# Transformer layer with gated rotary attention and squared-ReLU feed-forward block

A Trainium2 kernel in raw Bass, and a series of changes to it. Each change is traced through the code, then its result is given.

Each engine runs its own program for two batches. A front projects, rotates and places the first key and query stages and finds the first row maxima; then 16 units (four chunks of 512 queries by four head pairs) each run eight cycles of two key steps, and a tail does the output projection, the normalisations and the feed-forward part. In a unit the scalar engine writes exponentials to a ring of four `probs` slots, the tensor engine multiplies them with the values, gpsimd and the vector engine add them up in `acc`, and a matmul with ones turns the sums into denominators, which the vector engine folds into the gate. Most order comes from counting semaphores that their engine first raises by `PRIME` = 4, so that `done(n)` is n + 4 and waits for earlier uses that never happened pass at once. The sync queue carries most of the loads, the moves of placed rows and the stores.

## The inputs

The reference program's inputs, by name, type and shape:

~~~text
L0_attn_hidden_states: float32 [2, 2048, 256]
L0_attn_Wq: float32 [256, 1024]
L0_attn_Wk: float32 [256, 128]
L0_attn_Wv: float32 [256, 128]
L0_attn_Wo: float32 [512, 256]
L0_ffn_fast_b: float32 [16, 16]
L0_ffn_w_fc: float32 [1024, 256]
L0_ffn_w_proj: float32 [256, 1024]
L0_ffn_u: float32 [1024, 16]
L0_ffn_v: float32 [16, 256]
L0_ffn_gate: float32 []
~~~

## The kernel

This version passes the check below. Parts that the changes do not touch are left out, as marked.

~~~python
from contextlib import ExitStack
import numpy as np
import concourse.bass as bass
from concourse import mybir
F32 = mybir.dt.float32
F32R = mybir.dt.float32r
ALU = mybir.AluOpType
ACT = mybir.ActivationFunctionType
AX_X = mybir.AxisListType.X
P = 128
BATCH, SEQ, HID = 2, 2048, 256
HEADS, KVH, D = 8, 2, 64
ROT = D // 4
FFN, RANK = 1024, 16
EPS = 1e-5
CHUNK = 512
NCH = SEQ // CHUNK
PAIRS = HEADS // 2
UNITS = NCH * PAIRS
STEPS = SEQ // P
HC = HID // P
KEYCH = SEQ // CHUNK
TILES = CHUNK // P
PASSES = TILES * KEYCH
JT = FFN // P
STAGES = NCH + UNITS
RING = 4
SLOTS = 4
LEAD = 4
CYCLES = STEPS // 2
RECIP_CYCLES = (1, 2, 3, 4)
PARTS = len(RECIP_CYCLES)
AHEAD = 3
PRIME = 4
def done(n):
    return n + PRIME
def attention_cycles(eng, emit):
    for unit in range(UNITS):
        for y in range(CYCLES):
            emit(unit // PAIRS, unit % PAIRS, y)
def first(c, p):
    return isinstance(c, int) and c == 0 and p == 0
def exists(c, p, ahead):
    return not (isinstance(c, int) and c == NCH - 1 and p + ahead >= PAIRS)
def layer_kernel(nc, x, xT, wq, wk, wv, wo, fast_bT, w_fc, w_proj, uT, v_lr, gate, tables, ident_in, out):
    ctx = ExitStack()
    with ctx:
        def sb(name, shape, dt=F32):
            return ctx.enter_context(nc.sbuf_tensor(name, shape, dt))
        def ps(name, shape):
            return ctx.enter_context(nc.psum_tensor(name, shape, F32))
        def sem(name):
            return ctx.enter_context(nc.semaphore(name))
# ... lines 54 to 161 left out
        PE_SEMS = [q_ready, v_ready, max_ready, mt_ready, scores_ready, pv_done, den_ready, gate_ready,
# ... lines 163 to 173 left out
        ACT_SEMS = [q_copied, v_copied, *rounded, probs_ready, gate_copied, o_copied,
# ... lines 175 to 189 left out
        DVE_SEMS = [maxed, max8_done, m_copied, sum_b, den_used, recip_done, ln_chain, res_done, sq_split, y2_summed,
# ... lines 191 to 196 left out
        POOL_SEMS = [w_split, sum_a, og_step, squared, *rope_step, *low_done]
# ... lines 198 to 200 left out
        FRONT = [("k", 0, 0), ("q", 0, 1), ("k", 1, 2), ("k", 2, 3), ("k", 3, 0), ("q", 1, 1), ("q", 2, 0)]
        PRO = len(FRONT)
# ... lines 203 to 205 left out
        def behind(p, c):
            slot = (p + 1) % 2
            return slot, sum(f[2] == slot for f in FRONT) + c * (PAIRS // 2) + p // 2
# ... lines 209 to 254 left out
        def add_exponentials(eng, ops, b, c, p, t, hd, summed, after=None):
            n = (b * UNITS + c * PAIRS + p) * STEPS + t
            cols = slice(hd * CHUNK, (hd + 1) * CHUNK)
            if after is not None and t >= 1:
                eng.wait_ge(after, done(n + 1))
            total, part = acc[:, p % 2, cols], probs[:, t % RING, cols]
            if t == 1:
                eng.wait_ge(probs_ready, done(2 * n + hd + 1))
                eng.wait_ge(den_ready, done(b * UNITS + c * PAIRS + p - 1))
                ops.tensor_tensor(total, probs[:, (t - 1) % RING, cols], part, ALU.add).then_inc(summed, 2)
            elif t > 1:
                eng.wait_ge(probs_ready, done(2 * n + hd + 1))
                eng.wait_ge(summed, done(n))
                ops.tensor_tensor(total, total, part, ALU.add).then_inc(summed, 1)
        FRONT_BANKS = [[trio[:, 0, :], trio[:, 1, :], misc, ob[:, :], trio[:, 0, :], ob[:, :], trio[:, 0, :]],
                       [trio[:, 0, :], trio[:, 1, :], sc[:, 0, :], sc[:, 1, :], trio[:, 0, :], ob[:, :], trio[:, 0, :]]]
        V_BANKS = [trio[:, 1, :], misc]
        MAX_PAIRS = [sc[:, 0:2, :], sc[:, 2:4, :]]
# ... lines 273 to 278 left out
        ROTARY_ROWS = slice(0, P, 4)
        block = ctx.enter_context(nc.Block())
        @block.sync
        def _(sp):
# ... lines 283 to 306 left out
            def place_rest(stage, b, targets):
                slot = stage[0]
                sp.wait_ge(low_done[slot], done(uses(stage, b) + 1))
                for part, hd, dst in targets:
                    src = raw_words(part[slot][hd * D:(hd + 1) * D])
                    sp.dma_start(raw_words(dst), src).then_inc(placed[slot], 16)
            def place_max(b, c, p):
                sp.wait_ge(m_copied, done(b * UNITS + c * PAIRS + p + 1))
                sp.dma_start(raw_words(qb[0:1, p % PAIRS, :, :]), raw_words(mrow[:, :])).then_inc(m_placed, 16)
            def step(b):
                def emit(c, p, y):
                    if y == 1 and has_q(c, p):
                        load_tables(behind(p, c), b, c + (p + AHEAD) // PAIRS, ROTARY_ROWS)
                    if y == 3 and first(c, p):
                        place_early(sp, front(6), b, q_early(2))
                        place_rest(front(6), b, q_rest(2))
                    if y == 2 and behind_exists(c, p):
                        place_early(sp, behind(p - 1, c), b, q_early((p - 1 + AHEAD) % PAIRS))
                        place_rest(behind(p - 1, c), b, q_rest((p - 1 + AHEAD) % PAIRS))
                    if y == 2 and has_q(c, p):
                        swap_rows(behind(p, c), PRO + c * PAIRS + p, b)
                    if y == 6 and exists(c, p, 1):
                        place_max(b, c, p + 1)
                return emit
# ... lines 331 to 334 left out
            def front_tables(s, b):
                load_tables(front(s), b, FRONT[s][1] if FRONT[s][0] == "k" else 0,
                            ROTARY_ROWS if FRONT[s][2] < 2 or b == 0 else slice(None))
            def front_swap(s, b):
                swap_rows(front(s), s, b)
            def front_rest(s, b):
                what, n = FRONT[s][0:2]
                place_rest(front(s), b, k_rest(n) if what == "k" else q_rest(n))
            def store(n):
                sp.wait_ge(post_done, done(n + 1))
                sp.dma_start(out_tiles[:, n, :, :], yout).then_inc(y_stored, 16)
            def front_begin(b):
                if b == 0:
# ... lines 348 to 366 left out
                    sp.dma_start(wqg_sb[:, :, P:2 * HEADS * D], wq_v[:, :, P:2 * HEADS * D])\
                      .then_inc(weights_loaded, 16)
            front_begin(0)
            for b in range(BATCH):
                front_tables(4, b)
                front_swap(4, b)
                front_rest(0, b)
                if b == 0:
                    sp.dma_start(wp_nat, w_proj.rearrange("(h p) j -> p h j", p=P)).then_inc(wp_loaded, 16)
                if b >= 1:
                    store(b * NCH - 1)
                front_tables(5, b)
                front_rest(1, b)
                front_swap(5, b)
                front_rest(2, b)
                front_rest(3, b)
                front_rest(4, b)
                front_tables(6, b)
                sp.wait_ge(ones_set, 3)
                if b >= 1:
                    front_swap(6, b)
                front_rest(5, b)
                place_max(b, 0, 0)
                if b == 0:
                    front_swap(6, b)
                if b == 0:
                    sp.dma_start(wo_sb[:, :, :], wo.rearrange("(h p) n -> p h n", p=P)).then_inc(wo_loaded, 16)
                attention_cycles(sp, step(b))
                def load_residual(c, b=b):
                    n = b * NCH + c
                    if c == 0:
                        sp.wait_ge(og_step, done(2 * UNITS * (b + 1)))
                    sp.wait_ge(res_done, done(n * TILES))
                    sp.dma_start(xres, x_tiles[:, n, :, :]).then_inc(xres_loaded, 16)
                load_residual(0)
                if b < BATCH - 1:
                    sp.wait_ge(gate_ready, done((b + 1) * UNITS))
                    for n in range(NCH):
                        load_x(b + 1, n)
                    for slot in range(2):
                        sp.dma_start(table[slot][ROTARY_ROWS], tables[ROTARY_ROWS, 0, :, :])\
                          .then_inc(tables_loaded[slot], 16)
                load_residual(1)
                for c in range(NCH):
# ... lines 411 to 415 left out
                    if c < NCH - 1 or b == BATCH - 1:
                        store(n)
            sp.wait_ge(y_stored, 16 * (BATCH * NCH + 1))
        @block.tensor
        def _(pe):
            for s in PE_SEMS:
                pe.sem_inc(s, PRIME)
            def setup_gated_rank():
                pe.wait_ge(small_loaded, 16 * 5)
                nc.tensor.matmul(sc[0:RANK, 3, 0:HID], fbT_sb, v_lr_sb, start=True, stop=True).then_inc(setup_pe, 1)
            def setup_low_rank():
                pe.wait_ge(setup_act, 1)
                for j in range(JT):
                    mm = nc.tensor.matmul(sc[:, j // 2, (j % 2) * HID:(j % 2 + 1) * HID],
                                          uT_sb[:, j * P:(j + 1) * P], bv_sb, start=True, stop=True)
                mm.then_inc(setup_pe, 1)
# ... lines 432 to 513 left out
            def weighted_v(b, c, p, t):
# ... lines 515 to 519 left out
                for hd in range(2):
                    mm = nc.tensor.matmul(ob[hd * D:(hd + 1) * D, :], v_sb[:, t, kv * D:(kv + 1) * D],
                                          probs[:, t % RING, hd * CHUNK:(hd + 1) * CHUNK],
                                          start=(t == 0), stop=(t == STEPS - 1))
                mm.then_inc(pv_done, 1)
            def denominators(b, c, p, bank):
                unit = b * UNITS + c * PAIRS + p
                pe.wait_ge(sum_a, done((unit + 1) * STEPS))
                pe.wait_ge(sum_b, done((unit + 1) * STEPS))
                for hd in range(2):
                    mm = nc.tensor.matmul(bank[hd * D:(hd + 1) * D, :], ones[:, :],
                                          acc[:, p % 2, hd * CHUNK:(hd + 1) * CHUNK], start=True, stop=True)
                mm.then_inc(den_ready, 1)
            def step(b):
                def emit(c, p, y):
                    unit = b * UNITS + c * PAIRS + p
                    def look_ahead(j):
                        ahead = 1 + j // PASSES
                        if exists(c, p, ahead):
                            row_max(b, c, p + ahead, j % PASSES)
                    side_free = None
                    if y == 2 and not first(c, p):
                        side_free = (den_used, done(unit))
                    if y == 3 and has_q(c, p):
                        side_free = (q_copied, done(b * STAGES + c * PAIRS + PRO + p + 1))
                    if y == 7 and exists(c, p, 1):
                        side_free = (m_copied, done(unit + 2))
                    if y == 0:
                        side_free = (gate_copied, done(unit))
                    if setup_group(b, c, p, y - 1) is not None:
                        side_free = (setup_act, 6 + setup_group(b, c, p, y - 1))
                    scores(b, c, p, 2 * y, side_free)
                    scores(b, c, p, 2 * y + 1)
                    if (y == 1 and not first(c, p)) or (y == 2 and has_q(c, p)) or (y == 6 and exists(c, p, 1)) or y == 7\
                            or setup_group(b, c, p, y) is not None:
                        pe.wait_ge(probs_ready, done(2 * (unit * STEPS + 2 * y + 1)))
                    if y == 1 and not first(c, p):
                        denominators(b, c, p - 1, side)
                    if setup_group(b, c, p, y) is not None:
                        if setup_group(b, c, p, y) < 4:
                            setup_wp_transposes(setup_group(b, c, p, y))
                        else:
                            setup_scale_row()
                    if y == 2 and has_q(c, p):
                        project(wqg_sb, (p + AHEAD) % PAIRS * P, c + (p + AHEAD) // PAIRS, q_ready, side)
                    if y == 6 and exists(c, p, 1):
                        max_transpose(b, c, p + 1, side)
                    if y == 7:
                        project(wqg_sb, HEADS * D + p % PAIRS * P, c, gate_ready, side)
                    look_ahead(LEAD + 2 * y)
                    look_ahead(LEAD + 2 * y + 1)
                    weighted_v(b, c, p, 2 * y)
                    weighted_v(b, c, p, 2 * y + 1)
                return emit
            def output_projection(n, c):
                if c == 1:
                    pe.wait_ge(o_copied, done((n // NCH + 1) * UNITS))
                    pe.wait_ge(den_used, done((n // NCH + 1) * UNITS))
                else:
                    pe.wait_ge(res_done, done(n * TILES))
                for i in range(TILES):
                    for p in range(PAIRS):
                        mm = nc.tensor.matmul(projected(c, i), og[:, c * PAIRS + p, i * P:(i + 1) * P], wo_sb[:, p, :],
                                              start=(p == 0), stop=(p == PAIRS - 1))
                    if i % 2:
                        mm.then_inc(attn_ready, 1)
            def x1_transposes(n, x1):
                pe.wait_ge(x1_done, done((n + 1) * TILES))
                pe.wait_ge(x1t_split, done(n * HC))
                for h in range(HC):
                    for i in range(TILES):
                        tr = nc.tensor.transpose(sc[:, h, i * P:(i + 1) * P], x1[:, i, h * P:(h + 1) * P], ident[:, :])
                    tr.then_inc(x1t_ready, 1)
            def ffn_up(n):
                for j in range(JT):
                    if j >= 2:
                        pe.wait_ge(relu_done, done(n * JT + j - 1))
                    else:
                        pe.wait_ge(relu_done, done(n * JT))
                    for w, x1t in ((w_high, x1_high), (w_low, x1_high), (w_high, x1_low)):
                        for h in range(HC):
                            if j == 0 and w is w_high:
                                pe.wait_ge(x1t_copied if x1t is x1_high else x1t_split, done(n * HC + h + 1))
                            mm = nc.tensor.matmul(mx[:, j % 2, :], w[:, h, j * P:(j + 1) * P], x1t[:, h, :],
                                                  start=(w is w_high and x1t is x1_high and h == 0),
                                                  stop=(x1t is x1_low and h == HC - 1))
                    mm.then_inc(ffn1_ready, 1)
            def ffn_down(n, hidden_tiles):
                for j in hidden_tiles:
# ... lines 609 to 613 left out
                    for i in range(TILES):
                        bank = (ob if i < 2 else misc)[:, (i % 2) * HID:(i % 2 + 1) * HID]
                        for part in (sq_high, sq_low):
                            mm = nc.tensor.matmul(bank, part[:, j, i * P:(i + 1) * P], wpT[:, j, :],
                                                  start=(j == 0 and part is sq_high and i % 2 == 0),
                                                  stop=(j == JT - 1 and part is sq_low and i % 2 == 1))
                        if j == JT - 1 and i % 2:
                            mm.then_inc(ffn2_ready, 1)
            def front_project(s, b):
                what, n = FRONT[s][0:2]
                if s == 0 and b >= 1:
                    pe.wait_ge(relu_done, done(b * NCH * JT))
                if s == 2 and b >= 1:
                    pe.wait_ge(x1t_split, done(b * NCH * HC))
                if s == 5 and b >= 1:
                    pe.wait_ge(y2_done, done(b * NCH * TILES))
                if s >= 4:
                    pe.wait_ge(q_copied, done(b * STAGES + (0, 0, 0, 0, 1, 4, 5)[s]))
                if what == "k":
                    pe.wait_ge(x_loaded[n], 16 * (b + 1))
                    pe.wait_ge(k_loaded, 16)
                    project(wk_sb, 0, n, q_ready, FRONT_BANKS[min(b, 1)][s])
                else:
                    if n == 0:
                        pe.wait_ge(q_loaded, 16)
                    else:
                        pe.wait_ge(weights_loaded, 16 * 2)
                    project(wqg_sb, n * P, 0, q_ready, FRONT_BANKS[min(b, 1)][s])
            for b in range(BATCH):
                if b == 0:
                    front_project(0, b)
                    front_project(1, b)
                    setup_gated_rank()
                front_project(2, b)
                front_project(3, b)
                front_project(4, b)
                if b == 0:
                    setup_low_rank()
                    pe.wait_ge(setup_dve, 1)
                else:
                    pe.wait_ge(q_copied, done(b * STAGES + 4))
                def front_pair(p, i):
                    pe.wait_ge(maxed, done((b * UNITS + p) * PASSES + (i - 1 if p or i else 0)))
                    pass_of_two_heads(MAX_PAIRS[i % 2], p, i).then_inc(max_ready, 1)
                def front_maxima(i):
# ... lines 659 to 666 left out
                if b == 0:
                    setup_wfc_transposes(0)
                    setup_wfc_transposes(1)
                else:
                    front_project(5, b)
                front_maxima(2)
# ... lines 673 to 698 left out
                if b == 0:
                    front_project(6, b)
                v_half(6, b)
                front_maxima(14)
# ... lines 703 to 709 left out
                for i in range(2, LEAD):
                    front_pair(1, i)
                for slot in range(SLOTS):
                    stage = front([0, 1, 2, 3][slot]) if slot else front(4)
                    pe.wait_ge(placed[slot], placed_before(stage, b, 1))
                pe.wait_ge(ones_set, 3)
                pe.wait_ge(q_copied, done(b * STAGES + PRO))
                pe.wait_ge(v_copied, done((b + 1) * TILES))
                attention_cycles(pe, step(b))
                pe.wait_ge(gate_copied, done((b + 1) * UNITS))
                denominators(b, NCH - 1, PAIRS - 1, misc)
                first_n = b * NCH
                pe.wait_ge(wo_loaded, 16)
                output_projection(first_n, 0)
                output_projection(first_n + 1, 1)
                x1_transposes(first_n, x1s[0])
                pe.wait_ge(w_split, done(4 * (b + 1)))
                for c in range(NCH):
                    ffn_up(first_n + c)
                    if c + 2 < NCH:
                        if c + 2 == NCH - 1:
                            pe.wait_ge(og_step, done(2 * UNITS * (b + 1)))
                        output_projection(first_n + c + 2, c + 2)
                    if c == NCH - 1 and b < BATCH - 1:
                        front_project(0, b + 1)
                        front_project(1, b + 1)
                    ffn_down(first_n + c, range(JT - 2))
                    if c + 1 < NCH:
                        x1_transposes(first_n + c + 1, x1s[(c + 1) % 2])
                    ffn_down(first_n + c, range(JT - 2, JT))
        @block.scalar
        def _(act):
            for s in ACT_SEMS:
                act.sem_inc(s, PRIME)
            act.dma_start(fbT_sb, fast_bT).then_inc(small_loaded, 16)
            for dst, src in ((v_lr_sb, v_lr), (gate_sb[:, :], gate), (uT_sb, uT), (ident[:, :], ident_in)):
# ... lines 746 to 762 left out
            def copy_stage(stage, number, b, bank):
                slot = stage[0]
                act.wait_ge(q_ready, done(b * STAGES + number + 1))
                act.wait_ge(low_done[slot], done(uses(stage, b)))
                nc.scalar.copy(raw[slot], bank).then_inc(q_copied, 1)
# ... lines 768 to 773 left out
            def copy_v(g, b):
                act.wait_ge(v_ready, done(b * TILES + g + 1))
                nc.scalar.copy(v_sb[:, g * TILES:(g + 1) * TILES, :],
                               V_BANKS[g % 2].rearrange("p (a c) -> p a c", a=TILES)).then_inc(v_copied, 1)
            def copy_o(b, c, p):
                unit = b * UNITS + c * PAIRS + p
                act.wait_ge(pv_done, done((unit + 1) * STEPS))
                act.wait_ge(og_step, done(2 * unit))
                nc.scalar.copy(o_sb, ob[:, :]).then_inc(o_copied, 1)
            def exponential(b, c, p, t):
                n = (b * UNITS + c * PAIRS + p) * STEPS + t
                for hd in range(2):
                    act.wait_ge(scores_ready, done(2 * n + hd + 1))
                    if hd == 0:
                        act.wait_ge(pv_done, done(n + 1 - RING))
                        act.wait_ge(sum_a, done(n + 1 - RING))
                        act.wait_ge(sum_b, done(n + 1 - RING))
                    nc.scalar.activation(probs[:, t % RING, hd * CHUNK:(hd + 1) * CHUNK], score_bank(t, hd), ACT.Exp,
                                         scale=float(D) ** -0.5).then_inc(probs_ready, 1)
            def step(b):
                def emit(c, p, y):
                    unit = b * UNITS + c * PAIRS + p
                    if y == 0 and not first(c, p):
                        copy_o(b, c, p - 1)
                    exponential(b, c, p, 2 * y)
                    exponential(b, c, p, 2 * y + 1)
                    if setup_group(b, c, p, y) is not None:
                        setup_wp_copy(setup_group(b, c, p, y))
                    if y == 1 and first(c, p):
                        round_stage(front(6), b)
                    if y == 0 and behind_exists(c, p):
                        round_stage(behind(p - 1, c), b)
                    if y == 2 and has_q(c, p):
                        copy_stage(behind(p, c), PRO + c * PAIRS + p, b, side)
                    if y == 7:
                        act.wait_ge(gate_ready, done(unit + 1))
                        act.wait_ge(og_step, done(2 * unit))
                        nc.scalar.activation(e_sb, side, ACT.Exp, scale=-1.0)
                        nc.scalar.copy(g_sb, side).then_inc(gate_copied, 1)
                return emit
            def deviation(count):
                act.wait_ge(var_ready, done(count + 1))
                nc.scalar.activation(std[:, :], var_eps[:, :], ACT.Sqrt).then_inc(std_done, 1)
            def copy_x1(n):
# ... lines 818 to 825 left out
            def round_square(n, j):
# ... lines 827 to 829 left out
                nc.scalar.copy(sq_high[:, j, :], relu_ring[j % 4]).then_inc(sq_rounded, 1)
            def front_copy(s, b):
                if b >= 1 and s == 0:
                    act.wait_ge(sq_split, done(b * NCH * JT))
                if b >= 1 and s == 2:
                    act.wait_ge(y2_summed, done(b * NCH - 1))
                copy_stage(front(s), s, b, FRONT_BANKS[min(b, 1)][s])
            def front_round(s, b):
                what, n = FRONT[s][0:2]
                if b >= 1 and s in (1, 3):
                    act.wait_ge(ffn2_ready, done(2 * b * NCH))
                if b >= 1 and s == 2:
                    act.wait_ge(res_done, done(b * NCH * TILES))
                round_stage(front(s), b)
                place_early(act, front(s), b, k_early(n) if what == "k" else q_early(n))
            for b in range(BATCH):
                if b == 0:
                    front_copy(0, b)
                    front_copy(1, b)
                    setup_gate()
                    front_copy(2, b)
                    front_copy(3, b)
                    front_round(0, b)
                    front_round(1, b)
                    front_copy(4, b)
                    front_round(2, b)
                    front_round(3, b)
                    for g in range(4):
                        setup_wfc_copy(g)
                    front_round(4, b)
                    front_copy(5, b)
                    copy_v(0, b)
                    copy_v(1, b)
                    front_round(5, b)
                    copy_v(2, b)
                    front_copy(6, b)
                    copy_v(3, b)
                else:
                    front_round(0, b)
                    front_round(1, b)
                    front_copy(2, b)
                    front_copy(3, b)
                    front_round(2, b)
                    deviation(2 * b * NCH - 1)
                    front_copy(4, b)
                    front_round(3, b)
                    front_copy(5, b)
                    copy_v(0, b)
                    front_round(4, b)
                    copy_v(1, b)
                    copy_v(2, b)
                    front_round(5, b)
                    front_copy(6, b)
                    copy_v(3, b)
                attention_cycles(act, step(b))
                copy_o(b, NCH - 1, PAIRS - 1)
                for q in range(4):
                    h, cols = q // 2, slice(q % 2 * CHUNK, (q % 2 + 1) * CHUNK)
                    nc.scalar.copy(w_high[:, h, cols], wfcT[:, h, cols]).then_inc(w_rounded, 1)
                deviation(2 * b * NCH)
                for c in range(NCH):
                    n = b * NCH + c
                    copy_x1(n)
                    for j in range(JT + 1):
                        if j < JT:
                            relu(n, j)
                        if j >= 1:
                            round_square(n, j - 1)
                        if j == JT // 2 and c >= 1:
                            deviation(2 * n)
                    if c + 1 < NCH:
                        deviation(2 * n + 1)
                if b < BATCH - 1:
                    front_copy(0, b + 1)
                    front_copy(1, b + 1)
                else:
                    deviation(2 * (b + 1) * NCH - 1)
        @block.gpsimd
        def _(pool):
            for s in POOL_SEMS:
                pool.sem_inc(s, PRIME)
            def gate_factor(b, c, p):
                unit = b * UNITS + c * PAIRS + p
                pool.wait_ge(recip_done, done(PARTS * (unit + 1)))
                nc.gpsimd.tensor_tensor(e_sb, e_sb, g_sb, ALU.mult).then_inc(og_step, 1)
            def gated(b, c, p):
                unit = b * UNITS + c * PAIRS + p
                pool.wait_ge(og_step, done(2 * unit + 1))
                pool.wait_ge(o_copied, done(unit + 1))
                nc.gpsimd.tensor_tensor(og[:, c * PAIRS + p, :], o_sb, e_sb, ALU.mult)\
                  .then_inc(og_step, 1)
            def step(b):
                def emit(c, p, y):
                    add_exponentials(pool, nc.gpsimd, b, c, p, 2 * y, 0, sum_a, sum_b)
                    add_exponentials(pool, nc.gpsimd, b, c, p, 2 * y + 1, 0, sum_a, sum_b)
                    if y == 2 and first(c, p):
                        rope_low(nc.gpsimd, front(6), b)
                    if y == 1 and behind_exists(c, p):
                        rope_low(nc.gpsimd, behind(p - 1, c), b)
                    if y == 3 and has_q(c, p):
                        rope_cos(nc.gpsimd, behind(p, c), b)
                    if y == 4 and has_q(c, p):
                        rope_sin(nc.gpsimd, behind(p, c), b)
                    if y == 5 and not first(c, p):
                        gate_factor(b, c, p - 1)
                    if y == 6 and not first(c, p):
                        gated(b, c, p - 1)
                    if y == 7 and has_q(c, p):
                        rope_add(nc.gpsimd, behind(p, c), b)
                return emit
            nc.gpsimd.memset(kb[0:D, :, :].bitcast(F32), 0.0).then_inc(kb_cleared, 1)
            nc.gpsimd.memset(qb[0:D, :, :, :].bitcast(F32), 0.0).then_inc(ones_set, 1)
            pool.wait_ge(kb_cleared, 1)
            nc.gpsimd.memset(kb[0:1, :, :].bitcast(F32), 1.0).then_inc(ones_set, 1)
            def front_rope(s, b):
                rope_cos(nc.gpsimd, front(s), b)
                rope_sin(nc.gpsimd, front(s), b)
                rope_add(nc.gpsimd, front(s), b)
            def front_low(s, b):
                rope_low(nc.gpsimd, front(s), b)
            for b in range(BATCH):
                front_rope(0, b)
                if b == 0:
                    front_rope(1, b)
                front_low(0, b)
                front_rope(2, b)
                front_rope(3, b)
                front_low(1, b)
                front_rope(4, b)
                front_low(2, b)
                front_low(3, b)
                front_rope(5, b)
                front_low(4, b)
                front_low(5, b)
                front_rope(6, b)
                pool.wait_ge(y_stored, 16 * (NCH * b + 1))
                attention_cycles(pool, step(b))
                for q in range(4):
                    h, cols = q // 2, slice(q % 2 * CHUNK, (q % 2 + 1) * CHUNK)
                    pool.wait_ge(w_rounded, done(4 * b + q + 1))
                    nc.gpsimd.tensor_tensor(w_low[:, h, cols], wfcT[:, h, cols], w_high[:, h, cols].bitcast(F32),
                                            ALU.subtract).then_inc(w_split, 1)
                gate_factor(b, NCH - 1, PAIRS - 1)
                gated(b, NCH - 1, PAIRS - 1)
                if b < BATCH - 1:
                    nc.gpsimd.memset(late_v, 0.0).then_inc(rot_cleared, 2)
                with pool.Fori(0, NCH) as c:
                    n = b * NCH + c
                    for j in range(JT):
                        pool.wait_ge(relu_done, done(n * JT + j + 1))
                        square = relu_ring[j % 4]
                        nc.gpsimd.tensor_tensor(square, square, square, ALU.mult).then_inc(squared, 1)
        @block.vector
        def _(dve):
# ... lines 984 to 1022 left out
            def prepare_wp_below():
                dve.wait_ge(wp_loaded, 16)
                dve.wait_ge(small_loaded, 16 * 5)
                thresholds(slice(JT, JT + HC), wp_nat, FFN)
                for h in range(HC):
                    last = below(wp_w[:, h, :], wp_nat[:, h, :], JT + h)
                    nc.vector.tensor_scalar(wp_scale[:, h * P:(h + 1) * P], ident[:, :],
                                            full[:, JT + h:JT + h + 1], None, ALU.mult)
                link(last)
# ... lines 1032 to 1035 left out
            def two_columns(p, j):
                column = j % TILES * KEYCH + j // TILES
                return maxp[:, p % 2, column:column + PASSES + 1:PASSES]
            def reduce_max(b, c, p, j):
                unit = b * UNITS + c * PAIRS + p
                if j == 0:
                    dve.wait_ge(max8_done, done(unit - 1))
                dve.wait_ge(max_ready, done(unit * PASSES + j + 1))
                nc.vector.tensor_reduce(two_columns(p, j), MAX_PAIRS[j % 2], AX_X, ALU.max).then_inc(maxed, 1)
            def final_max(b, c, p):
                unit = b * UNITS + c * PAIRS + p
                dve.wait_ge(maxed, done((unit + 1) * PASSES))
                dve.wait_ge(mt_ready, done(unit))
                nc.vector.tensor_reduce(max8[:, :], maxp[:, p % 2, :].rearrange("p (q k) -> p q k", k=KEYCH),
                                        AX_X, ALU.max).then_inc(max8_done, 1)
            def copy_max(b, c, p, bank):
                unit = b * UNITS + c * PAIRS + p
                dve.wait_ge(mt_ready, done(unit + 1))
                dve.wait_ge(m_placed, 16 * (unit + 1))
                nc.vector.tensor_scalar(mrow[:, :], bank[0:2 * TILES, 0:P], -1.0, None, ALU.mult)\
                  .then_inc(m_copied, 1)
            def fold_denominator(b, c, p, bank):
                unit = b * UNITS + c * PAIRS + p
                dve.wait_ge(den_ready, done(unit + 1))
                dve.wait_ge(gate_copied, done(unit + 1))
                nc.vector.scalar_tensor_tensor(out=e_sb, in0=e_sb, scalar=1.0, in1=bank,
                                               op0=ALU.add, op1=ALU.mult).then_inc(den_used, 1)
            def reciprocal(b, c, p, q):
                unit, cols = b * UNITS + c * PAIRS + p, slice(q * CHUNK // PARTS, (q + 1) * CHUNK // PARTS)
                if q == 0:
                    dve.wait_ge(den_used, done(unit + 1))
                nc.vector.reciprocal(e_sb[:, cols], e_sb[:, cols]).then_inc(recip_done, 1)
            def step(b):
                def emit(c, p, y):
                    def look_ahead(j):
                        ahead = 1 + j // PASSES
                        if exists(c, p, ahead):
                            reduce_max(b, c, p + ahead, j % PASSES)
                            if j == PASSES - 1:
                                final_max(b, c, p + 1)
                    add_exponentials(dve, nc.vector, b, c, p, 2 * y, 1, sum_b)
                    if y == 1 and not first(c, p):
                        fold_denominator(b, c, p - 1, side)
                    if y == 6 and exists(c, p, 1):
                        copy_max(b, c, p + 1, side)
                    look_ahead(LEAD + 2 * y)
                    add_exponentials(dve, nc.vector, b, c, p, 2 * y + 1, 1, sum_b)
                    look_ahead(LEAD + 2 * y + 1)
                    if b == 0 and first(c, p) and y in (2, 4):
                        prepare_wp_above(y // 2 - 1)
                    if y in RECIP_CYCLES and not first(c, p):
                        reciprocal(b, c, p - 1, RECIP_CYCLES.index(y))
                return emit
            LN_LINKS = 2 * TILES + 2
            WP_LINKS = 4
            setup_links = chain[0] + WP_LINKS
            def variances(count, src):
                base = setup_links + count * LN_LINKS
                end = TILES - 1
                nc.vector.bn_stats(stats[:, 0, :], src[:, 0, :]).then_inc(ln_chain, 1)
                for i in range(end):
                    dve.wait_ge(ln_chain, done(base + 2 * i + 1))
                    nc.vector.bn_stats(stats[:, i + 1, :], src[:, i + 1, :]).then_inc(ln_chain, 1)
                    nc.vector.bn_aggr(mv[:, i, :], stats[:, i, :]).then_inc(ln_chain, 1)
                dve.wait_ge(ln_chain, done(base + 2 * end + 1))
                nc.vector.tensor_scalar_add(var_eps[:, 0:end], mv[:, 0:end, 1], EPS).then_inc(ln_chain, 1)
                nc.vector.bn_aggr(mv[:, end, :], stats[:, end, :]).then_inc(ln_chain, 1)
                dve.wait_ge(ln_chain, done(base + 2 * TILES + 1))
                nc.vector.tensor_scalar_add(var_eps[:, end:TILES], mv[:, end:TILES, 1], EPS).then_inc(var_ready, 1)
            def normalise(count, src, dst, signal):
                dve.wait_ge(std_done, done(count + 1))
                nc.vector.reciprocal(rstd[:, :], std[:, :]).then_inc(ln_chain, 1)
                dve.wait_ge(ln_chain, done(setup_links + (count + 1) * LN_LINKS))
                for i in range(TILES):
# ... lines 1110 to 1114 left out
            def residual_add(n):
                dve.wait_ge(xres_loaded, 16 * (n + 1))
                for i in range(TILES):
                    if i % 2 == 0:
                        dve.wait_ge(attn_ready, done(2 * n + i // 2 + 1))
                    nc.vector.tensor_tensor(y1[:, i, :], projected(n % NCH, i), xres[:, i, :], ALU.add)\
                      .then_inc(res_done, 1)
            def first_stats(n, count):
                dve.wait_ge(res_done, done((n + 1) * TILES))
                variances(count, y1)
            def first_norm(c, count):
                normalise(count, y1, x1s[c % 2], x1_done)
            def second_sum(n, c):
                for i in range(TILES):
                    if i % 2 == 0:
                        dve.wait_ge(ffn2_ready, done(2 * n + i // 2 + 1))
                    bank = (ob if i < 2 else misc)[:, (i % 2) * HID:(i % 2 + 1) * HID]
                    nc.vector.tensor_tensor(y2[:, i, :], bank, wp_scale[:, :], ALU.mult).then_inc(y2_done, 1)
                for i in range(TILES):
                    dve.wait_ge(y2_done, done(n * TILES + i + 1))
                    last = nc.vector.tensor_tensor(y2[:, i, :], y2[:, i, :], x1s[c % 2][:, i, :], ALU.add)
                last.then_inc(y2_summed, 1)
                dve.wait_ge(y2_summed, done(n + 1))
            def second_norm(n, count):
                dve.wait_ge(y_stored, 16 * (n + 1))
                normalise(count, y2, yout, None).then_inc(post_done, 1)
            def split_x1(n):
                dve.wait_ge(ffn1_ready, done(n * JT))
                for h in range(HC):
                    dve.wait_ge(x1t_copied, done(n * HC + h + 1))
                    nc.vector.tensor_tensor(x1_low[:, h, :], sc[:, h, :], x1_high[:, h, :].bitcast(F32),
                                            ALU.subtract).then_inc(x1t_split, 1)
            def split_square(n, j):
                dve.wait_ge(sq_rounded, done(n * JT + j + 1))
                nc.vector.tensor_tensor(sq_low[:, j, :], relu_ring[j % 4], sq_high[:, j, :].bitcast(F32),
                                        ALU.subtract).then_inc(sq_split, 1)
            for b in range(BATCH):
                def front_reduce(p, i):
                    if i == 0:
                        dve.wait_ge(max8_done, done(b * UNITS + p - 1))
                    dve.wait_ge(max_ready, done((b * UNITS + p) * PASSES + i + 1))
                    nc.vector.tensor_reduce(two_columns(p, i), MAX_PAIRS[i % 2], AX_X, ALU.max).then_inc(maxed, 1)
                for i in range(PASSES):
                    if b >= 1 and i == TILES:
                        variances(2 * b * NCH - 1, y2)
                        second_norm(b * NCH - 1, 2 * b * NCH - 1)
                    front_reduce(0, i)
                final_max(b, 0, 0)
                for i in range(LEAD):
                    front_reduce(1, i)
                    if i == 0:
                        copy_max(b, 0, 0, ob[:, :])
                if b == 0:
                    prepare_wp_below()
                dve.wait_ge(y_stored, 16 * (NCH * b + 1))
                attention_cycles(dve, step(b))
                fold_denominator(b, NCH - 1, PAIRS - 1, misc)
                for q in range(PARTS):
                    reciprocal(b, NCH - 1, PAIRS - 1, q)
                count = 2 * NCH * b
                residual_add(b * NCH)
                first_stats(b * NCH, count)
                first_norm(0, count)
                for c in range(NCH):
                    n = b * NCH + c
                    split_x1(n)
                    if c + 1 < NCH:
                        residual_add(n + 1)
                    if c >= 1:
                        second_sum(n - 1, c - 1)
                        variances(count + 2 * c, y2)
                    for j in range(JT):
                        split_square(n, j)
                        if j == JT // 2 - 1 and c >= 1:
                            second_norm(n - 1, count + 2 * c)
                        if j == JT - 3 and c + 1 < NCH:
                            first_stats(n + 1, count + 2 * c + 1)
# ... lines 1192 to 1197 left out
                second_sum((b + 1) * NCH - 1, NCH - 1)
            variances(2 * BATCH * NCH - 1, y2)
            second_norm(BATCH * NCH - 1, 2 * BATCH * NCH - 1)
def has_q(c, p):
    return not (isinstance(c, int) and c == NCH - 1 and p >= 1)
# ... lines 1203 to 1208 left out
def raw_words(ap):
    return ap.bitcast(F32)
# ... lines 1211 to 1225 left out
def kernel(**inputs):
# ... lines 1227 to 1241 left out
    aps = {k: nc.dram_tensor(f"in_{k}", v.shape, mybir.dt.from_np(v.dtype), kind="ExternalInput").ap()
           for k, v in arrays.items()}
    out = nc.dram_tensor("out_y", (BATCH * SEQ, HID), F32, kind="ExternalOutput").ap()
# ... lines 1245 to 1248 left out
~~~

## The check

Each version is built for the chip and then run in the instruction-level simulator with its race detector on. The run must end, and the outputs must be finite and agree with the reference within bounds. A version can fail by a data race (a PSUM bank conflict among them), a semaphore race, a deadlock, NaN or inf, wrong values, a read of memory that it has not written, or a refusal by the build. The simulator fills memory that was never written with NaN and refuses most reads of bytes that still belong to an earlier tile.

## Change 1, to the kernel above

This one passes the check and is taken as given; a later change starts from it.

~~~diff
--- before.py
+++ after.py
@@ -395,7 +395,7 @@
                 def load_residual(c, b=b):
                     n = b * NCH + c
                     if c == 0:
-                        sp.wait_ge(og_step, done(2 * UNITS * (b + 1)))
+                        sp.wait_ge(den_ready, done(UNITS * (b + 1) - 1))
                     sp.wait_ge(res_done, done(n * TILES))
                     sp.dma_start(xres, x_tiles[:, n, :, :]).then_inc(xres_loaded, 16)
                 load_residual(0)
~~~

## Change 2, on top of change 1

~~~diff
--- before.py
+++ after.py
@@ -574,7 +574,6 @@
             def output_projection(n, c):
                 if c == 1:
                     pe.wait_ge(o_copied, done((n // NCH + 1) * UNITS))
-                    pe.wait_ge(den_used, done((n // NCH + 1) * UNITS))
                 else:
                     pe.wait_ge(res_done, done(n * TILES))
                 for i in range(TILES):
@@ -716,11 +715,11 @@
                 pe.wait_ge(q_copied, done(b * STAGES + PRO))
                 pe.wait_ge(v_copied, done((b + 1) * TILES))
                 attention_cycles(pe, step(b))
-                pe.wait_ge(gate_copied, done((b + 1) * UNITS))
-                denominators(b, NCH - 1, PAIRS - 1, misc)
                 first_n = b * NCH
                 pe.wait_ge(wo_loaded, 16)
                 output_projection(first_n, 0)
+                pe.wait_ge(gate_copied, done((b + 1) * UNITS))
+                denominators(b, NCH - 1, PAIRS - 1, trio[:, 0, :])
                 output_projection(first_n + 1, 1)
                 x1_transposes(first_n, x1s[0])
                 pe.wait_ge(w_split, done(4 * (b + 1)))
@@ -1168,13 +1167,15 @@
                     prepare_wp_below()
                 dve.wait_ge(y_stored, 16 * (NCH * b + 1))
                 attention_cycles(dve, step(b))
-                fold_denominator(b, NCH - 1, PAIRS - 1, misc)
-                for q in range(PARTS):
-                    reciprocal(b, NCH - 1, PAIRS - 1, q)
                 count = 2 * NCH * b
+                dve.wait_ge(pv_done, done((b + 1) * UNITS * STEPS))
+                dve.wait_ge(sum_a, done((b + 1) * UNITS * STEPS))
                 residual_add(b * NCH)
                 first_stats(b * NCH, count)
                 first_norm(0, count)
+                fold_denominator(b, NCH - 1, PAIRS - 1, trio[:, 0, :])
+                for q in range(PARTS):
+                    reciprocal(b, NCH - 1, PAIRS - 1, q)
                 for c in range(NCH):
                     n = b * NCH + c
                     split_x1(n)
~~~

The change moves the last pair's denominators after the first output_projection and into trio[:, 0, :], moves its fold after first_norm, drops a den_used wait, and adds pv_done and sum_a waits before residual_add. Two things are to be checked: whether fold_denominator has read trio[:, 0, :] before ffn_up writes any bank overlapping it, and whether residual_add writes y1 only after the last readers of those bytes.

The fold now reads trio[:, 0, :], and `ffn_up` writes `mx[:, j % 2, :]`. `front_project` shows the overlap: for a later batch, stage 0 goes to trio[:, 0, :] and first waits `pe.wait_ge(relu_done, done(b * NCH * JT))`, the end of the reads of `mx`.

In batch 0 the vector engine runs `residual_add`, `first_stats`, `first_norm`, then `fold_denominator`. The tensor engine's `x1_transposes` waits `x1_done` at `done(4)`, which `first_norm` signals before the fold. `ffn_up(0)` at j = 0 waits `relu_done` at `done(0)`, already met, and `x1t_copied` at `done(1)`. `w_split` comes from gpsimd subtractions that precede `gate_factor`. `x1t_split`, which does follow the fold, guards in `ffn_up(0)` only the later `x1_low` matmuls. No wait on `den_used` is left on this path, so the first matmul into `mx` and the fold's read meet in one bank with no order.

At the second place, `pv_done` and `sum_a` at `done(256)` cover all 16 × 16 steps, so the tensor and gpsimd readers of `probs` have ended. The bank collision decides.

Verdict: it fails with a data race.

Result: the version failed with a data race.

~~~text
PsumBankConflict: PSUM bank conflict (core 0): PE WRITE(trio) and the earlier DVE READ(trio) both use PSUM bank 4, partitions 0-31, and nothing orders them: the earlier instruction is DVE instruction #668 and engine PE is only synchronized with DVE instructions through #667. Two engines may not access one 2048-byte PSUM bank within the same 32-partition quadrant at the same time, reads included and whether or not their bytes overlap (here partitions 0-127 on DVE and 0-127 on PE): the bank is one single-ported RAM per partition and the hardware does not arbitrate. On trn2 the NEFF runs to completion and NRT reports TRAINIUM_NC_ERROR_TYPE_PSUM_COLLISION (NRT_EXEC_COMPLETED_WITH_ERR, code 1004), a colliding read can return corrupted data and a colliding Activation or DVE write is mostly dropped; measured for every pairing of a PE write, an Activation read or write and a DVE read or write in one block, clean across quadrants and across banks. Order the two with a semaphore wait, or put them on different banks. (neuron-cc's scheduler fences such pairs, in a pass concourse does not run; Tile serializes the accesses to each PSUM bank.)
[cut]
~~~

## Change 3, to the kernel above

This one passes the check and is taken as given; later changes start from it.

~~~diff
--- before.py
+++ after.py
@@ -373,8 +373,6 @@
                 front_rest(0, b)
                 if b == 0:
                     sp.dma_start(wp_nat, w_proj.rearrange("(h p) j -> p h j", p=P)).then_inc(wp_loaded, 16)
-                if b >= 1:
-                    store(b * NCH - 1)
                 front_tables(5, b)
                 front_rest(1, b)
                 front_swap(5, b)
@@ -385,10 +383,12 @@
                 sp.wait_ge(ones_set, 3)
                 if b >= 1:
                     front_swap(6, b)
+                place_max(b, 0, 0)
                 front_rest(5, b)
-                place_max(b, 0, 0)
                 if b == 0:
                     front_swap(6, b)
+                else:
+                    store(b * NCH - 1)
                 if b == 0:
                     sp.dma_start(wo_sb[:, :, :], wo.rearrange("(h p) n -> p h n", p=P)).then_inc(wo_loaded, 16)
                 attention_cycles(sp, step(b))
@@ -644,8 +644,8 @@
                     front_project(0, b)
                     front_project(1, b)
                     setup_gated_rank()
-                front_project(2, b)
-                front_project(3, b)
+                    front_project(2, b)
+                    front_project(3, b)
                 front_project(4, b)
                 if b == 0:
                     setup_low_rank()
@@ -733,6 +733,8 @@
                     if c == NCH - 1 and b < BATCH - 1:
                         front_project(0, b + 1)
                         front_project(1, b + 1)
+                        front_project(2, b + 1)
+                        front_project(3, b + 1)
                     ffn_down(first_n + c, range(JT - 2))
                     if c + 1 < NCH:
                         x1_transposes(first_n + c + 1, x1s[(c + 1) % 2])
@@ -805,6 +807,8 @@
                         round_stage(behind(p - 1, c), b)
                     if y == 2 and has_q(c, p):
                         copy_stage(behind(p, c), PRO + c * PAIRS + p, b, side)
+                    if y == 7 and first(c, p) and b >= 1:
+                        act.wait_ge(post_done, done(b * NCH))
                     if y == 7:
                         act.wait_ge(gate_ready, done(unit + 1))
                         act.wait_ge(og_step, done(2 * unit))
@@ -867,10 +871,7 @@
                 else:
                     front_round(0, b)
                     front_round(1, b)
-                    front_copy(2, b)
-                    front_copy(3, b)
                     front_round(2, b)
-                    deviation(2 * b * NCH - 1)
                     front_copy(4, b)
                     front_round(3, b)
                     front_copy(5, b)
@@ -881,6 +882,7 @@
                     front_round(5, b)
                     front_copy(6, b)
                     copy_v(3, b)
+                    deviation(2 * b * NCH - 1)
                 attention_cycles(act, step(b))
                 copy_o(b, NCH - 1, PAIRS - 1)
                 for q in range(4):
@@ -902,6 +904,8 @@
                 if b < BATCH - 1:
                     front_copy(0, b + 1)
                     front_copy(1, b + 1)
+                    front_copy(2, b + 1)
+                    front_copy(3, b + 1)
                 else:
                     deviation(2 * (b + 1) * NCH - 1)
         @block.gpsimd
@@ -920,6 +924,8 @@
                   .then_inc(og_step, 1)
             def step(b):
                 def emit(c, p, y):
+                    if b >= 1 and c == 0 and p == 1 and y == 0:
+                        pool.wait_ge(y_stored, 16 * (NCH * b + 1))
                     add_exponentials(pool, nc.gpsimd, b, c, p, 2 * y, 0, sum_a, sum_b)
                     add_exponentials(pool, nc.gpsimd, b, c, p, 2 * y + 1, 0, sum_a, sum_b)
                     if y == 2 and first(c, p):
@@ -951,8 +957,11 @@
                 front_rope(0, b)
                 if b == 0:
                     front_rope(1, b)
-                front_low(0, b)
-                front_rope(2, b)
+                    front_low(0, b)
+                    front_rope(2, b)
+                else:
+                    front_rope(2, b)
+                    front_low(0, b)
                 front_rope(3, b)
                 front_low(1, b)
                 front_rope(4, b)
@@ -962,7 +971,6 @@
                 front_low(4, b)
                 front_low(5, b)
                 front_rope(6, b)
-                pool.wait_ge(y_stored, 16 * (NCH * b + 1))
                 attention_cycles(pool, step(b))
                 for q in range(4):
                     h, cols = q // 2, slice(q % 2 * CHUNK, (q % 2 + 1) * CHUNK)
@@ -1073,6 +1081,8 @@
                             reduce_max(b, c, p + ahead, j % PASSES)
                             if j == PASSES - 1:
                                 final_max(b, c, p + 1)
+                    if b >= 1 and c == 0 and p == 1 and y == 0:
+                        dve.wait_ge(y_stored, 16 * (NCH * b + 1))
                     add_exponentials(dve, nc.vector, b, c, p, 2 * y, 1, sum_b)
                     if y == 1 and not first(c, p):
                         fold_denominator(b, c, p - 1, side)
@@ -1155,18 +1165,17 @@
                     dve.wait_ge(max_ready, done((b * UNITS + p) * PASSES + i + 1))
                     nc.vector.tensor_reduce(two_columns(p, i), MAX_PAIRS[i % 2], AX_X, ALU.max).then_inc(maxed, 1)
                 for i in range(PASSES):
-                    if b >= 1 and i == TILES:
-                        variances(2 * b * NCH - 1, y2)
-                        second_norm(b * NCH - 1, 2 * b * NCH - 1)
                     front_reduce(0, i)
                 final_max(b, 0, 0)
                 for i in range(LEAD):
                     front_reduce(1, i)
                     if i == 0:
                         copy_max(b, 0, 0, ob[:, :])
+                if b >= 1:
+                    variances(2 * b * NCH - 1, y2)
+                    second_norm(b * NCH - 1, 2 * b * NCH - 1)
                 if b == 0:
                     prepare_wp_below()
-                dve.wait_ge(y_stored, 16 * (NCH * b + 1))
                 attention_cycles(dve, step(b))
                 fold_denominator(b, NCH - 1, PAIRS - 1, misc)
                 for q in range(PARTS):
~~~

## Change 4, on top of change 3

~~~diff
--- before.py
+++ after.py
@@ -971,6 +971,7 @@
                 front_low(4, b)
                 front_low(5, b)
                 front_rope(6, b)
+                pool.wait_ge(y_stored, 16 * (NCH * b + 1))
                 attention_cycles(pool, step(b))
                 for q in range(4):
                     h, cols = q // 2, slice(q % 2 * CHUNK, (q % 2 + 1) * CHUNK)
@@ -1081,8 +1082,6 @@
                             reduce_max(b, c, p + ahead, j % PASSES)
                             if j == PASSES - 1:
                                 final_max(b, c, p + 1)
-                    if b >= 1 and c == 0 and p == 1 and y == 0:
-                        dve.wait_ge(y_stored, 16 * (NCH * b + 1))
                     add_exponentials(dve, nc.vector, b, c, p, 2 * y, 1, sum_b)
                     if y == 1 and not first(c, p):
                         fold_denominator(b, c, p - 1, side)
~~~

The change puts a y_stored wait before attention_cycles on the gpsimd engine and removes the vector engine's y_stored wait from its step. Two things are to be checked: whether the vector engine's writes to acc in pair 1 are still ordered after the store has read yout, and whether the gpsimd wait can be met without any work that gpsimd does after it.

In batch 1, pair 1 is unit 17. The vector engine first writes its `acc` slot at t = 1, n = 273, after `probs_ready` reaches `done(548)`. The exponential for n = 273 waits `act.wait_ge(sum_a, done(n + 1 - RING))`, `done(270)`, which is gpsimd's add at t = 13 of unit 16. That add follows the new wait for `y_stored` at 80 on a queue each core serves in order (the Trainium skill's TensorE page). `second_norm` waits for 16(n + 1) before rewriting `yout`, so stores never overlap and 80 means that store 3 has landed. The vector write is ordered after that read through `sum_a` and `probs_ready`.

For batch 1 the gpsimd wait stands after `front_rope(6, b)` and `front_low(5, b)`. The store needs `post_done` from `second_norm` and `std_done` from `deviation(2 * b * NCH - 1)`, both ahead of their engines' attention. Before the store, sync places rows only up to `front_rest(5, b)`; stage 6's low part is first placed in `step`, afterwards. Batch 0 asks for 16, which `second_norm(0, ...)` also finds before any store. No later gpsimd work is needed.

Verdict: it passes the check.

Result: the version passed the check.

## Change 5, on top of change 3

~~~diff
--- before.py
+++ after.py
@@ -383,12 +383,10 @@
                 sp.wait_ge(ones_set, 3)
                 if b >= 1:
                     front_swap(6, b)
+                front_rest(5, b)
                 place_max(b, 0, 0)
-                front_rest(5, b)
                 if b == 0:
                     front_swap(6, b)
-                else:
-                    store(b * NCH - 1)
                 if b == 0:
                     sp.dma_start(wo_sb[:, :, :], wo.rearrange("(h p) n -> p h n", p=P)).then_inc(wo_loaded, 16)
                 attention_cycles(sp, step(b))
@@ -644,8 +642,8 @@
                     front_project(0, b)
                     front_project(1, b)
                     setup_gated_rank()
-                    front_project(2, b)
-                    front_project(3, b)
+                front_project(2, b)
+                front_project(3, b)
                 front_project(4, b)
                 if b == 0:
                     setup_low_rank()
@@ -957,11 +955,8 @@
                 front_rope(0, b)
                 if b == 0:
                     front_rope(1, b)
-                    front_low(0, b)
-                    front_rope(2, b)
-                else:
-                    front_rope(2, b)
-                    front_low(0, b)
+                front_low(0, b)
+                front_rope(2, b)
                 front_rope(3, b)
                 front_low(1, b)
                 front_rope(4, b)
~~~

The change restores the order of front_rest(5) and place_max and of front_low(0) and front_rope(2), removes the store(b * NCH - 1) call, and runs front_project for stages 2 and 3 in every batch's front. Two things are to be checked: whether y_stored reaches every count that is waited for, and whether q_ready rises exactly once per stage.

In batch 0 the sync loop stores n = 0, 1 and 2, because `if c < NCH - 1 or b == BATCH - 1:` leaves out n = 3, and the call for n = 3 is gone. `second_norm` for n = 0 asks for 16 before any store, so 16 is there at the start and `y_stored` stops at 64. Gpsimd and the vector engine wait for 80 at pair 1, `y == 0`, of batch 1.

The tail of batch 0 still calls `front_project(2, b + 1)` and `front_project(3, b + 1)`, and the front of batch 1 calls both stages again: 22 rises of `q_ready` for 20 stages. Stage 2 goes to sc[:, 0, :] both times. The first call raises `q_ready` to `done(23)`, which lets the scalar engine's `front_copy(2, b + 1)` read that bank. The second call's waits, `x1t_split`, `x_loaded[1]` and `k_loaded`, were met by the first, and `front_project` waits on `q_copied` only `if s >= 4:`.

So the second projection writes sc[:, 0, :] during the copy's read, a bank collision. It comes in the front, before the attention cycle in which the `y_stored` waits would hang.

Verdict: it fails with a data race.

Result: the version failed with a data race.

~~~text
PsumBankConflict: PSUM bank conflict (core 0): PE WRITE(sc) and the earlier Activation READ(sc) both use PSUM bank 0, partitions 0-31, and nothing orders them: the earlier instruction is Activation instruction #717 and engine PE is only synchronized with Activation instructions through #714. Two engines may not access one 2048-byte PSUM bank within the same 32-partition quadrant at the same time, reads included and whether or not their bytes overlap (here partitions 0-127 on Activation and 0-127 on PE): the bank is one single-ported RAM per partition and the hardware does not arbitrate. On trn2 the NEFF runs to completion and NRT reports TRAINIUM_NC_ERROR_TYPE_PSUM_COLLISION (NRT_EXEC_COMPLETED_WITH_ERR, code 1004), a colliding read can return corrupted data and a colliding Activation or DVE write is mostly dropped; measured for every pairing of a PE write, an Activation read or write and a DVE read or write in one block, clean across quadrants and across banks. Order the two with a semaphore wait, or put them on different banks. (neuron-cc's scheduler fences such pairs, in a pass concourse does not run; Tile serializes the accesses to each PSUM bank.)
[cut]
~~~
